# A change to a kernel

A Trainium2 kernel in raw Bass. Each change is traced through the code before it is run; then its result is given, and at the end why.

## The inputs

From the reference program:

~~~python
kernel_name = 'mk_hybrid_d1_jaxref_r8_80ab53'
~~~

The reference program's inputs, by name, type and shape:

~~~text
L0_attn_a_x: float32 [2, 1024, 128]
L0_attn_a_Wq: float32 [128, 128]
L0_attn_a_Wk: float32 [128, 128]
L0_attn_a_Wv: float32 [128, 128]
L0_attn_a_Wo: float32 [128, 128]
L0_attn_b_W_in: float32 [128, 136]
L0_attn_b_b_in: float32 [136]
L0_attn_b_W_g: float32 [136, 8]
L0_attn_b_b_g: float32 [8]
L0_attn_b_W_out: float32 [136, 128]
L0_attn_b_b_out: float32 [128]
L0_ffn_gate_w: float32 [16, 128]
L0_ffn_gate_bias: float32 [16]
L0_ffn_gate_proj: float32 [16, 176, 128]
L0_ffn_up_proj: float32 [16, 176, 128]
L0_ffn_down_proj: float32 [16, 128, 176]
L0_ffn_shared_gate_w: float32 [352, 128]
L0_ffn_shared_up_w: float32 [352, 128]
L0_ffn_shared_down_w: float32 [128, 352]
~~~

## The kernel

This version passes the check below. Parts that the changes do not touch are left out, as marked.

~~~python
import concourse.bass as bass
from concourse import mybir
from contextlib import ExitStack
P = 128
BATCH, SEQ, D = 2, 1024, 128
TILES = BATCH * SEQ // P
BT = 4
BLK = BT * P
NBLK = TILES // BT
HEADS, HD = 16, 8
E, I, NS = 16, 176, 2
GROUPS, TOPG, TOPK = 4, 2, 4
GE = E // GROUPS
HALVES = 2
EH = E // HALVES
BAND = P // EH
HU = I // BAND
EU = HALVES * HU
SHARED = I * NS
UNITS = EU + -(-SHARED // P)
HID = UNITS * P
SHARED_AT = (0, HU + 1, 2 * HU + 2)
HALF_AT = (1, HU + 2)
SD = 8
GATE_AT = 32
SMALL = GATE_AT + SD
KVW = D + HEADS
LN_EPS, DEN_EPS, TOPK_EPS, TINY = 1e-5, 1e-6, 1e-20, 1e-20
PARTS = 3
WCH = 5
PIECES = UNITS // WCH
RING = 3
EARLY = 6
LAG = 3
HBUF = 5
R_STATS, R_POW, R_Z, R_TURN, R_OUT, R_LO, R_LOGIT, R_GUARD, R_SCORE, R_TURN_CW, R_CW_OUT = 0, 1, 3, 4, 5, 6, 6, 6, 7, 22, 23
R_RANK = (8, 9, 10, 12, 13, 15, 16, 18, 19)
B_NUM, B_DEN, B_TURN, B_OUT, B_PROJ, B_SUM = 8, 9, 12, 13, 14, 15
M_TURN, M_SUM, M_STATS, M_POW, M_Z, M_TURN_Z, M_OUT = 0, 1, 2, 3, 5, 6, 7
M_GATE, M_SIG, M_SCAN, M_MIX, M_X = 9, 10, 12, 15, 16
F_FOLD, F_OUT = 17, 18
Y_OUT = LAG - 1
O_TURN, O_SUM, O_TURN2, O_SUM2 = 0, 1, 6, 7
def hybrid_kernel(nc, A, out):
    f32, f32r, bf16 = mybir.dt.float32, mybir.dt.float32r, mybir.dt.bfloat16
    ALU, ACT, AX = mybir.AluOpType, mybir.ActivationFunctionType, mybir.AxisListType
    ds = bass.ds
    ctx = ExitStack()
    with ctx:
        def sb(name, shape, dt=f32):
            return ctx.enter_context(nc.sbuf_tensor(name, shape, dt))
        def sem(name):
            return ctx.enter_context(nc.semaphore(name))
# ... lines 54 to 59 left out
        expert_of = sb("expert_of", [P, HALVES * P], bf16)
        x_tok = sb("x_tok", [P, TILES, D])
        silu_sb = sb("silu_sb", [P, 2, BLK])
        act_sb = sb("act_sb", [P, 2, BLK])
# ... lines 64 to 67 left out
        w_o = sb("w_o", [P, D])
        cos_t = sb("cos_t", [P, SEQ // P, D // 2])
        sin_t = sb("sin_t", [P, SEQ // P, 2, D // 2])
        head_mask = sb("head_mask", [P, KVW])
        rot_a = sb("rot_a", [P, 2, 2, 2, D // 2])
# ... lines 73 to 82 left out
        xcur = sb("xcur", [P, BT, D])
# ... lines 84 to 86 left out
        zr = sb("zr", [P, BT, D])
# ... lines 88 to 132 left out
        wsum = sb("wsum", [P, 4, BT])
        cw = sb("cw", [P, BT, E])
        cw_left = sb("cw_left", [P, 2, BT, E])
        cw_parts = sb("cw_parts", [P, BT, P], bf16)
        ident = sb("ident", [P, P])
        ident_bf = sb("ident_bf", [P, P], bf16)
        neg_half = sb("neg_half", [P, SEQ // P])
        class Norm:
            def __init__(self, name, n):
                self.n = n
                self.stats = sb(f"{name}_stats", [P, n, 6])
                self.mv = sb(f"{name}_mv", [P, 5, n])
                self.mean = sb(f"{name}_mean", [P, n])
                self.vpe = sb(f"{name}_vpe", [P, n])
                self.rstd = sb(f"{name}_rstd", [P, n])
                self.stats_ready, self.mv_ready = sem(f"{name}_stats_ready"), sem(f"{name}_mv_ready")
                self.vpe_ready, self.rstd_ready = sem(f"{name}_vpe_ready"), sem(f"{name}_rstd_ready")
                self.z_ready = sem(f"{name}_z_ready")
        attn_ln, route_ln, rec_ln = Norm("attn", SEQ // P), Norm("route", BT), Norm("rec", BT)
        ps = ctx.enter_context(nc.psum_tensor("ps", [P, 8, BLK], f32))
        PS_G, PS_U, PS_C, PS_Y, PS_A, PS_B = (0, 1), (2, 3), 4, 5, 6, 7
        def bank(b):
            return ps[:, b, :]
        def tiles(b):
            return ps[:, b, :].rearrange("p (t d) -> p t d", t=BT)
        fold_mix, fold_mix_s = ps[:, PS_A, 0:D], ps[0:SD + 1, PS_A, D:2 * D]
        fold_small, fold_bias = ps[:, PS_A, 2 * D:2 * D + SMALL], ps[0:SMALL, PS_A, 3 * D:3 * D + 1]
        psB_bf = ps[:, PS_B, 0:BLK // 2].bitcast(bf16)
        x_loaded = [sem(f"x_loaded{i}") for i in range(BATCH)]
        attn_loaded, const_loaded = sem("attn_loaded"), sem("const_loaded")
        piece_loaded = [sem(f"piece_loaded{i}") for i in range(RING)]
        piece_hi, piece_lo = sem("piece_hi"), sem("piece_lo")
        ident_zero, ident_ready = sem("ident_zero"), sem("ident_ready")
        z_turned, zT_ready, qkv_ready, rot_mul = sem("z_turned"), sem("zT_ready"), sem("qkv_ready"), sem("rot_mul")
        rot_ready, v_ready, qk_ready, kv_turned = sem("rot_ready"), sem("v_ready"), sem("qk_ready"), sem("kv_turned")
        qT_ready, kv_out, kv_summed, kv_ready = sem("qT_ready"), sem("kv_out"), sem("kv_summed"), sem("kv_ready")
        num_ready, den_ready, rden_ready, att_ready = sem("num_ready"), sem("den_ready"), sem("rden_ready"), sem("att_ready")
        att_turned, attT_ready, proj_ready, x_ready = sem("att_turned"), sem("attT_ready"), sem("proj_ready"), sem("x_ready")
        zr_turned, zrT_ready, xh_ready, xl_ready = sem("zr_turned"), sem("zrT_ready"), sem("xh_ready"), sem("xl_ready")
        logits_ready, logit_out, scores_ready = sem("logits_ready"), sem("logit_out"), sem("scores_ready")
        route_step = sem("route_step")
        cw_split, cw_turned, routed = sem("cw_split"), sem("cw_turned"), sem("routed")
        g_ready, u_ready, c_ready = sem("g_ready"), sem("u_ready"), sem("c_ready")
        silu_ready, act_ready, hid_ready = sem("silu_ready"), sem("act_ready"), sem("hid_ready")
        hi_ready, lo_ready, down_done, y_out = sem("hi_ready"), sem("lo_ready"), sem("down_done"), sem("y_out")
        y_turned, xcur_ready, zm_turned, zmT_ready = sem("y_turned"), sem("xcur_ready"), sem("zm_turned"), sem("zmT_ready")
        fold_ps, folded = sem("fold_ps"), sem("folded")
        gate_ps, thT_ready, scan_step, mix_ready = sem("gate_ps"), sem("thT_ready"), sem("scan_step"), sem("mix_ready")
        out_ready, out_stored = sem("out_ready"), sem("out_stored")
        block = ctx.enter_context(nc.Block())
        ATTN_IN = ("w_qkv", "w_o", "head_mask", "cos", "sin")
        CONST_IN = ("w_route", "bias_route", "tile_inner", "thr_g", "lower_g", "expert_of", "w_inT",
                    "w_inT_s", "w_in_s", "b_in", "b_in_s", "w_g", "w_g_s", "b_small_in", "w_out", "w_out_s", "keep")
        place = {"w_qkv": w_qkv, "w_o": w_o, "head_mask": head_mask, "cos": cos_t, "sin": sin_t, "w_route": w_route,
                 "bias_route": bias_route, "tile_inner": tile_inner, "thr_g": thr_g, "lower_g": lower_g,
                 "expert_of": expert_of, "w_inT": w_inT, "w_inT_s": w_inT_s, "w_in_s": w_in_s, "b_in": b_in,
                 "b_in_s": b_in_s, "w_g": w_g, "w_g_s": w_g_s, "b_small_in": b_small_in, "w_out": w_out, "w_out_s": w_out_s, "keep": keep}
        LOGIT_STEPS, ROUTE_STEPS, CW_SPLITS, MV_STEPS, SCAN_STEPS, FOLDED = 5, 35, 2 * PARTS - 1, 6, 5, 5
        FFN_BLOCKS = 2 * NBLK
        LAST_REC = NBLK + 1
        a_z, a_zT, a_bank = (z, zr, z, z), (zT, zrT, zT, zT), (0, 1, 0, 1)
        qkv_banks, q_bank, kv_bank = ((2, 3, 6, 7), (2, 3, 6, 7), (2, 3, 2, 3), (2, 3, 2, 3)), 4, 5
        def started(steps):
            return [steps, next(steps)]
        def beside(sides, u):
            for side in sides:
                while side[1] <= u:
                    side[1] = next(side[0], 2 * UNITS)
        def freed(p, u):
            return p * UNITS + u - 1 if u >= 2 else p * UNITS - u
        def product_done(p, u):
            w, through = (u - 2, p) if u >= 2 else (UNITS - 1 - u, p - 1)
            if w in SHARED_AT:
                return hid_ready, through * UNITS + w + 1
            return act_ready, through * EU + routed_units(w) + 1
        def routed_units(u):
            return u - sum(s < u for s in SHARED_AT)
        def pieces(split):
            for n in range(EARLY, 3 * PIECES):
                yield 2 * (n - EARLY)
                split(n)
        def attn_block(p):
            return p + 2
        def weight_piece(n):
            w, c = n % 3, n // 3
            return w, slice(c * WCH * P, (c + 1) * WCH * P)
        @block.sync
        def _(sp):
            x_in = A["x"].rearrange("(t p) d -> p t d", p=P)
            for i in range(BATCH):
                half = slice(i * SEQ // P, (i + 1) * SEQ // P)
                sp.dma_start(x_tok[:, half, :], x_in[:, half, :]).then_inc(x_loaded[i], 16)
            for name in ATTN_IN:
                sp.dma_start(place[name][:], A[name]).then_inc(attn_loaded, 16)
            for n in range(3 * PIECES):
                if n == RING:
                    for name in CONST_IN:
                        sp.dma_start(place[name][:], A[name]).then_inc(const_loaded, 16)
                if n >= RING:
                    sp.wait_ge(piece_lo, n - RING + 1)
                w, cols = weight_piece(n)
                sp.dma_start(stage[:, n % RING, :], A[("gate_proj", "up_proj", "down_proj")[w]][:, cols])\
                    .then_inc(piece_loaded[n % RING], 16)
            for o in range(NBLK):
                sp.wait_ge(out_ready, o + 1)
                sp.dma_start(out.rearrange("(b t p) d -> b p t d", p=P, t=BT)[o], xcur[:, :, :]).then_inc(out_stored, 16)
            sp.wait_ge(out_stored, 16 * NBLK)
        @block.gpsimd
        def _(pool):
            nc.gpsimd.memset(ident[:, :], 0.0).then_inc(ident_zero, 1)
            nc.gpsimd.memset(neg_half[:, :], -0.5)
            nc.gpsimd.memset(v_pad[:, :, :], 1.0)
            nc.gpsimd.memset(cw_parts[:, :, :], 0.0)
            nc.gpsimd.memset(stT[:, :], 1.0)
            nc.gpsimd.memset(carry[:, :], 0.0)
            pool.wait_ge(ident_zero, 1)
            nc.gpsimd.affine_select(out=ident[:, :], in_=ident[:, :], compare_op=ALU.not_equal, fill=1.0,
                                    base=0, pattern=[[-1, P]], channel_multiplier=1).then_inc(ident_ready, 1)
            def rstd(ln, k):
                pool.wait_ge(ln.vpe_ready, k + 1)
                nc.gpsimd.tensor_tensor(ln.rstd[:, :], ln.vpe[:, :], neg_half[:, 0:ln.n], ALU.pow).then_inc(ln.rstd_ready, 1)
            def rotate(a, t):
                n = a * BT + t
                pool.wait_ge(rot_mul, 2 * n + 2)
                if n >= 2:
                    pool.wait_ge(qk_ready, n - 1)
                nc.gpsimd.tensor_tensor(rot[:, t % 2, :, 0, :], rot_a[:, t % 2, :, 0, :],
                                        rot_b[:, t % 2, :, 1, :], ALU.add)
                nc.gpsimd.tensor_tensor(rot[:, t % 2, :, 1, :], rot_a[:, t % 2, :, 1, :],
                                        rot_b[:, t % 2, :, 0, :], ALU.add).then_inc(rot_ready, 1)
            def weight_lo(n):
                w, cols = weight_piece(n)
                pool.wait_ge(piece_hi, n + 1)
                nc.gpsimd.tensor_tensor(W_lo[w][:, cols], stage[:, n % RING, :], W_hi[w][:, cols].bitcast(f32),
                                        ALU.subtract).then_inc(piece_lo, 1)
            def route(r, slot):
                yield R_POW
                rstd(route_ln, r)
                yield R_LO
                pool.wait_ge(xh_ready, r + 1)
                nc.gpsimd.tensor_tensor(xl[:, ds(slot * BLK, BLK)], zrT[:, :],
                                        xh[:, ds(slot * BLK, BLK)].bitcast(f32), ALU.subtract).then_inc(xl_ready, 1)
            def recur(m):
                yield M_POW
                rstd(rec_ln, m)
            def ffn(p, sides):
                for u in range(UNITS):
                    pool.wait_ge(hi_ready, p * UNITS + u + 1)
                    nc.gpsimd.tensor_tensor(hid_lo[:, u % HBUF, :], hid_sb[:, u % 2, :],
                                            hid_hi[:, u % HBUF, :].bitcast(f32), ALU.subtract).then_inc(lo_ready, 1)
                    beside(sides, u)
            pool.wait_ge(ident_ready, 1)
            rstd(attn_ln, 0)
            rstd(attn_ln, 1)
            for a in range(2):
                for t in range(BT):
                    rotate(a, t)
            r0 = started(route(0, 0))
            weight_lo(0)
            rotate(2, 0)
            rotate(2, 1)
            weight_lo(1)
            beside([r0], R_POW)
            rotate(2, 2)
            rotate(2, 3)
            beside([r0], R_LO)
            weight_lo(2)
            weight_lo(3)
# ... lines 301 to 305 left out
            ffn(1, [started(route(2, 2))])
            with pool.Fori(2, LAST_REC + 1) as p:
                ffn(p, [started(route(p + 1, (p + 1) % NBLK)), started(recur(p - 2))])
            ffn(FFN_BLOCKS - 2, [started(route(FFN_BLOCKS - 1, NBLK - 1))])
            ffn(FFN_BLOCKS - 1, [])
        @block.scalar
        def _(act):
            def turned(a):
                act.wait_ge(z_turned, a + 1)
                nc.scalar.activation(a_zT[a][:, :], bank(a_bank[a]), ACT.Copy).then_inc(zT_ready, 1)
            def values(a, t):
                n = a * BT + t
                src = bank(qkv_banks[a][t])
                if a and t == 0:
                    act.wait_ge(kv_turned, a)
                act.wait_ge(rot_mul, 2 * n + 2)
                nc.scalar.activation(v_pad[:, t, 0:D], src[:, 2 * D:3 * D], ACT.Copy).then_inc(v_ready, 1)
                act.wait_ge(rot_ready, n + 1)
                nc.scalar.activation(qk[:, t, :, :], rot[:, t % 2, :, :, :].rearrange("p a b d -> p a (b d)"),
                                     ACT.Relu).then_inc(qk_ready, 1)
            def queries(a):
                act.wait_ge(kv_turned, a + 1)
                nc.scalar.activation(qT[:, a * BLK:(a + 1) * BLK], bank(q_bank), ACT.Copy).then_inc(qT_ready, 1)
            def weight_hi(n):
                w, cols = weight_piece(n)
                act.wait_ge(piece_loaded[n % RING], 16 * (n // RING + 1))
                nc.scalar.activation(W_hi[w][:, cols], stage[:, n % RING, :], ACT.Copy).then_inc(piece_hi, 1)
            def attend(b, attT):
                yield B_OUT
                act.wait_ge(att_turned, b + 1)
                nc.scalar.activation(attT[:, :], bank(PS_A), ACT.Copy).then_inc(attT_ready, 1)
            def route(r, slot):
                yield R_OUT
                act.wait_ge(zr_turned, r + 1)
                nc.scalar.activation(zrT[:, :], bank(PS_B), ACT.Copy).then_inc(zrT_ready, 1)
                nc.scalar.activation(xh[:, ds(slot * BLK, BLK)], bank(PS_B), ACT.Copy).then_inc(xh_ready, 1)
                yield R_SCORE
                act.wait_ge(logit_out, LOGIT_STEPS * (r + 1))
                nc.scalar.activation(silu_logit[:, :], logit[:, 1, :], ACT.Silu).then_inc(scores_ready, 1)
                yield R_CW_OUT
                act.wait_ge(cw_turned, r + 1)
                act.wait_ge(xl_ready, r + 1)
                nc.scalar.activation(cwT[:, ds(slot * BLK, BLK)], psB_bf, ACT.Copy).then_inc(routed, 1)
            def y_copy(p, turned_before):
                act.wait_ge(down_done, p * UNITS)
                if turned_before:
                    act.wait_ge(y_turned, p - 1)
                nc.scalar.activation(yT[:, :], bank(PS_Y), ACT.Copy).then_inc(y_out, 1)
            def leave(p, turned_before=True):
                yield Y_OUT
                y_copy(p, turned_before)
            def recur(m):
                yield M_OUT
                act.wait_ge(zm_turned, m + 1)
                nc.scalar.activation(zT[:, :], bank(PS_A), ACT.Copy).then_inc(zmT_ready, 1)
                yield M_SIG
                act.wait_ge(gate_ps, m + 1)
                nc.scalar.activation(thT, ps[GATE_AT:SMALL, PS_A, :], ACT.Tanh,
                                     bias=b_half[GATE_AT:SMALL, 0:1], scale=0.5).then_inc(thT_ready, 1)
            def hid_high(p, u, first):
                act.wait_ge(hid_ready, p * UNITS + u + 1)
                if not first or u >= HBUF:
                    act.wait_ge(down_done, p * UNITS + u + 1 - HBUF)
                nc.scalar.activation(hid_hi[:, u % HBUF, :], hid_sb[:, u % 2, :], ACT.Copy).then_inc(hi_ready, 1)
            def ffn(p, sides, first=False):
                for u in range(UNITS):
                    act.wait_ge(g_ready, p * UNITS + u + 1)
                    if not first or u >= 2:
                        act.wait_ge(*product_done(p, u))
                    nc.scalar.activation(silu_sb[:, u % 2, :], bank(PS_G[u % 2]), ACT.Silu).then_inc(silu_ready, 1)
                    if u >= 1:
                        hid_high(p, u - 1, first)
                    beside(sides, u)
                hid_high(p, UNITS - 1, first)
            act.wait_ge(ident_ready, 1)
            nc.scalar.activation(ident_bf[:, :], ident[:, :], ACT.Copy).then_inc(ident_ready, 1)
            turned(0)
# ... lines 383 to 398 left out
            values(2, 3)
            beside([r0], R_OUT)
            queries(2)
            beside([r0], R_SCORE)
            turned(3)
            weight_hi(2)
# ... lines 405 to 409 left out
            weight_hi(4)
            beside([b1], B_OUT)
            queries(3)
            weight_hi(5)
            beside([r0], R_CW_OUT)
            ffn(0, [started(pieces(weight_hi)), started(route(1, 1)), started(attend(attn_block(0), zT))], first=True)
            ffn(1, [started(leave(1, False)), started(route(2, 2)), started(attend(attn_block(1), zT))])
            act.wait_ge(folded, FOLDED)
            with act.Fori(2, LAST_REC + 1) as p:
                ffn(p, [started(leave(p)), started(route(p + 1, (p + 1) % NBLK)), started(recur(p - 2))])
            ffn(FFN_BLOCKS - 2, [started(leave(FFN_BLOCKS - 2)), started(route(FFN_BLOCKS - 1, NBLK - 1))])
            ffn(FFN_BLOCKS - 1, [started(leave(FFN_BLOCKS - 1))])
            y_copy(FFN_BLOCKS, True)
        @block.vector
        def _(dve):
            def norm_stats(ln, k, src):
                for t in range(ln.n):
                    nc.vector.bn_stats(ln.stats[:, t, :], src(t)).then_inc(ln.stats_ready, 1)
                stats, mv = ln.stats, ln.mv
                dve.wait_ge(ln.stats_ready, ln.n * k + ln.n)
                nc.vector.tensor_tensor(mv[:, 0, :], stats[:, :, 1], stats[:, :, 4], ALU.add).then_inc(ln.mv_ready, 1)
                nc.vector.tensor_tensor(mv[:, 1, :], stats[:, :, 1], stats[:, :, 4], ALU.subtract).then_inc(ln.mv_ready, 1)
                nc.vector.tensor_tensor(mv[:, 2, :], stats[:, :, 2], stats[:, :, 5], ALU.add).then_inc(ln.mv_ready, 1)
                dve.wait_ge(ln.mv_ready, MV_STEPS * k + 3)
                nc.vector.scalar_tensor_tensor(out=mv[:, 3, :], in0=mv[:, 1, :], scalar=0.25, in1=mv[:, 1, :],
                                               op0=ALU.mult, op1=ALU.mult).then_inc(ln.mv_ready, 1)
                nc.vector.tensor_scalar(mv[:, 4, :], mv[:, 2, :], 1.0 / D, LN_EPS, ALU.mult, ALU.add).then_inc(ln.mv_ready, 1)
                nc.vector.tensor_scalar(ln.mean[:, :], mv[:, 0, :], 0.5, None, ALU.mult).then_inc(ln.mv_ready, 1)
                dve.wait_ge(ln.mv_ready, MV_STEPS * k + 6)
                nc.vector.tensor_tensor(ln.vpe[:, :], mv[:, 3, :], mv[:, 4, :], ALU.add).then_inc(ln.vpe_ready, 1)
            def norm(ln, k, dst, src, t0=0):
                dve.wait_ge(ln.rstd_ready, k + 1)
                for t in range(BT):
                    nc.vector.tensor_scalar(dst[:, t, :], src(t), ln.mean[:, t0 + t:t0 + t + 1],
                                            ln.rstd[:, t0 + t:t0 + t + 1], ALU.subtract, ALU.mult).then_inc(ln.z_ready, 1)
            def tile_of(b):
                def src(t):
                    return x_tok[:, ds(b * BT + t, 1), :].rearrange("p t d -> p (t d)")
                return src
            def attn_stats(i):
                norm_stats(attn_ln, i, lambda t: x_tok[:, i * SEQ // P + t, :])
            def attn_norm(a):
                if a >= 2:
                    dve.wait_ge(z_turned, a if a == 3 else 1)
                norm(attn_ln, a // 2, a_z[a], lambda t: x_tok[:, a * BT + t, :], a % 2 * BT)
            def rotate(a, t):
                n, pos = a * BT + t, a % 2 * BT + t
                pst = ps[:, qkv_banks[a][t], 0:2 * D].rearrange("p (a b d) -> p a b d", a=2, b=2)
                dve.wait_ge(qkv_ready, n + 1)
                if n >= 2:
                    dve.wait_ge(rot_ready, n - 1)
                nc.vector.tensor_tensor(
                    rot_a[:, t % 2].rearrange("p a b d -> p (a b) d"), pst.rearrange("p a b d -> p (a b) d"),
                    cos_t[:, pos:pos + 1, :].to_broadcast([P, 4, D // 2]), ALU.mult).then_inc(rot_mul, 1)
                nc.vector.tensor_tensor(
                    rot_b[:, t % 2], pst,
                    sin_t[:, pos:pos + 1, :, :].to_broadcast([P, 2, 2, D // 2]), ALU.mult).then_inc(rot_mul, 1)
            def sum_kv(a):
                dve.wait_ge(kv_turned, a + 1)
                if a % 2 == 0:
                    nc.vector.tensor_copy(kv_half[:, :], ps[:, kv_bank, 0:KVW]).then_inc(kv_out, 1)
                else:
                    i = a // 2
                    dve.wait_ge(kv_out, 2 * i + 1)
                    nc.vector.tensor_tensor(kv_sum[:, :], ps[:, kv_bank, 0:KVW], kv_half[:, :], ALU.add).then_inc(kv_out, 1)
                    dve.wait_ge(kv_out, 2 * i + 2)
                    nc.vector.tensor_tensor(kv[:, i, :], kv_sum[:, :], head_mask[:, :], ALU.mult).then_inc(kv_ready, 1)
            def attend(b):
                yield B_DEN
                dve.wait_ge(num_ready, b + 1)
                nc.vector.tensor_scalar(den[:, :], ps[:, PS_B, 0:BT * HEADS], DEN_EPS, None, ALU.add).then_inc(den_ready, 1)
                dve.wait_ge(den_ready, b + 1)
                nc.vector.reciprocal(rden[:, :], den[:, :]).then_inc(rden_ready, 1)
                dve.wait_ge(rden_ready, b + 1)
                nc.vector.tensor_tensor(xcur[:, :, :].rearrange("p t (h e) -> p (t h) e", h=HEADS),
                                        bank(PS_A).rearrange("p (h e) -> p h e", e=HD),
                                        rden[:, :, None].to_broadcast([P, BT * HEADS, HD]), ALU.mult).then_inc(att_ready, 1)
                yield B_SUM
                dve.wait_ge(proj_ready, b + 1)
                nc.vector.tensor_tensor(x_tok[:, b * BT:(b + 1) * BT, :], tiles(PS_A), x_tok[:, b * BT:(b + 1) * BT, :],
                                        ALU.add).then_inc(x_ready, 1)
            def route(r, b):
                yield R_STATS
                dve.wait_ge(x_ready, r + 1)
                norm_stats(route_ln, r, tile_of(b))
                yield R_Z
                norm(route_ln, r, zr, tile_of(b))
                yield R_GUARD
                dve.wait_ge(logits_ready, r + 1)
                x = logit[:, 3, :]
                nc.vector.tensor_copy(x, ps[:, PS_B, 0:BT * E]).then_inc(logit_out, 1)
                dve.wait_ge(logit_out, LOGIT_STEPS * r + 1)
                nc.vector.scalar_tensor_tensor(out=logit[:, 0, :], in0=x, scalar=-1.0, in1=x,
                                               op0=ALU.mult, op1=ALU.min).then_inc(logit_out, 1)
                nc.vector.tensor_scalar(positive[:, :], x, 0.0, None, ALU.is_gt).then_inc(logit_out, 1)
                dve.wait_ge(logit_out, LOGIT_STEPS * r + 2)
                nc.vector.tensor_scalar(logit[:, 1, :], logit[:, 0, :], -TINY, None, ALU.min).then_inc(logit_out, 1)
                dve.wait_ge(logit_out, LOGIT_STEPS * r + 4)
                nc.vector.reciprocal(logit[:, 2, :], logit[:, 1, :]).then_inc(logit_out, 1)
                yield R_RANK[0]
                dve.wait_ge(scores_ready, r + 1)
                dve.wait_ge(logit_out, LOGIT_STEPS * (r + 1))
                done = [0]
                def step(ins):
                    done[0] += 1
                    ins.then_inc(route_step, 1)
                def after(n):
                    dve.wait_ge(route_step, r * ROUTE_STEPS + n)
                def tt(o, a, b, op):
                    step(nc.vector.tensor_tensor(o, a, b, op))
                tt(half_sig[:, 0, :], silu_logit[:, :], logit[:, 2, :], ALU.mult)
                after(1)
                tt(half_sig[:, 1, :], positive[:, :], half_sig[:, 0, :], ALU.subtract)
                after(2)
                step(nc.vector.scalar_tensor_tensor(out=scores[:, :, :].rearrange("p t e -> p (t e)"), in0=half_sig[:, 1, :],
                                                    scalar=-1.0, in1=half_sig[:, 1, :], op0=ALU.mult, op1=ALU.max))
                after(3)
                tt(sfc[:, :, :], scores[:, :, :], bias_route[:, None, :].to_broadcast([P, BT, E]), ALU.add)
# ... lines 528 to 592 left out
                step(nc.vector.tensor_reduce(wsum[:, 0, :], masked[:, :, :], AX.X, ALU.add))
                yield R_RANK[7]
                after(32)
                step(nc.vector.tensor_scalar(wsum[:, 1, :], wsum[:, 0, :], TOPK_EPS, None, ALU.add))
                after(33)
                step(nc.vector.reciprocal(wsum[:, 2, :], wsum[:, 1, :]))
                after(34)
                tt(cw[:, :, :], masked[:, :, :], wsum[:, 2, :, None].to_broadcast([P, BT, E]), ALU.mult)
                yield R_RANK[8]
                after(35)
                assert done[0] == ROUTE_STEPS
                left = cw[:, :, :]
                for part in range(PARTS):
# ... lines 606 to 608 left out
                    if part < PARTS - 1:
                        nc.vector.tensor_tensor(cw_left[:, part, :, :], left, here, ALU.subtract).then_inc(cw_split, 1)
                        dve.wait_ge(cw_split, r * CW_SPLITS + 2 * part + 2)
                        left = cw_left[:, part, :, :]
            def fold():
                yield F_OUT
                dve.wait_ge(fold_ps, 1)
                nc.vector.tensor_copy(w_mix[:, :], fold_mix).then_inc(folded, 1)
                nc.vector.tensor_tensor(w_mix_s[:, :], fold_mix_s, w_out_s[:, :], ALU.add).then_inc(folded, 1)
                nc.vector.tensor_tensor(w_small[:, :], fold_small, w_in_s[:, :], ALU.add).then_inc(folded, 1)
                nc.vector.tensor_tensor(b_small[:, :], fold_bias, b_small_in[:, :], ALU.add).then_inc(folded, 1)
                dve.wait_ge(folded, FOLDED - 1)
                nc.vector.tensor_scalar(b_half[:, :], b_small[:, :], 0.5, None, ALU.mult).then_inc(folded, 1)
            def recur(m):
                def cur(t):
                    return xcur[:, t, :]
                yield M_SUM
                dve.wait_ge(y_turned, m + 1)
                nc.vector.tensor_tensor(xcur[:, :, :], tiles(PS_A), x_tok[:, ds(m * BT, BT), :], ALU.add).then_inc(xcur_ready, 1)
                yield M_STATS
                dve.wait_ge(xcur_ready, m + 1)
                norm_stats(rec_ln, m, cur)
                yield M_Z
                norm(rec_ln, m, z, cur)
                yield M_SCAN
                dve.wait_ge(thT_ready, m + 1)
                nc.vector.tensor_scalar(gT, thT, 0.5, 0.5, ALU.mult, ALU.add).then_inc(scan_step, 1)
                nc.vector.tensor_scalar(omgT, thT, -0.5, 0.5, ALU.mult, ALU.add).then_inc(scan_step, 1)
                dve.wait_ge(scan_step, SCAN_STEPS * m + 2)
                nc.vector.scalar_tensor_tensor(out=inT, in0=ps[0:SD, PS_A, :], scalar=b_small[0:SD, 0:1], in1=omgT,
                                               op0=ALU.add, op1=ALU.mult).then_inc(scan_step, 1)
                yield M_SCAN + 1
                dve.wait_ge(scan_step, SCAN_STEPS * m + 3)
                nc.vector.tensor_tensor_scan(stT[0:SD, :], gT, inT, carry[:, 0:1], ALU.mult, ALU.add).then_inc(scan_step, 1)
                dve.wait_ge(scan_step, SCAN_STEPS * m + 4)
                nc.vector.tensor_tensor(carry[:, 0:1], stT[0:SD, BLK - 1:BLK], keep[:, ds(m, 1)], ALU.mult).then_inc(scan_step, 1)
                yield M_X
                dve.wait_ge(mix_ready, m + 1)
                nc.vector.tensor_tensor(x_tok[:, ds(m * BT, BT), :], tiles(PS_A), xcur[:, :, :], ALU.add).then_inc(x_ready, 1)
            def output(o, unit=O_SUM):
                yield unit
                dve.wait_ge(y_turned, NBLK + o + 1)
                if o:
                    dve.wait_ge(out_stored, 16 * o)
                nc.vector.tensor_tensor(xcur[:, :, :], tiles(PS_A), x_tok[:, o * BT:(o + 1) * BT, :], ALU.add)\
                    .then_inc(out_ready, 1)
            def ffn(p, sides, first=False):
                for u in range(UNITS):
                    n = p * UNITS + u
                    if u >= 1 and u - 1 not in SHARED_AT:
                        if u - 1 in HALF_AT:
                            dve.wait_ge(c_ready, HALVES * p + HALF_AT.index(u - 1) + 1)
                        dve.wait_ge(act_ready, p * EU + routed_units(u))
                        if not first or u >= 3:
                            dve.wait_ge(lo_ready, freed(p, u - 1))
                        nc.vector.tensor_tensor(hid_sb[:, (u - 1) % 2, :], bank(PS_C), act_sb[:, (u - 1) % 2, :],
                                                ALU.mult).then_inc(hid_ready, 1)
                    dve.wait_ge(silu_ready, n + 1)
                    dve.wait_ge(u_ready, n + 1)
                    if u not in SHARED_AT:
                        if not first or u >= 2:
                            dve.wait_ge(hid_ready, freed(p, u))
                        dst, told = act_sb, act_ready
                    else:
                        if not first or u >= 2:
                            dve.wait_ge(lo_ready, freed(p, u))
                        dst, told = hid_sb, hid_ready
                    nc.vector.tensor_tensor(dst[:, u % 2, :], bank(PS_U[u % 2]), silu_sb[:, u % 2, :], ALU.mult).then_inc(told, 1)
                    beside(sides, u)
            dve.wait_ge(x_loaded[0], 16)
# ... lines 679 to 686 left out
            rotate(1, 0)
            rotate(1, 1)
            sum_kv(0)
            rotate(1, 2)
            rotate(1, 3)
            attn_norm(2)
            sum_kv(1)
            r0, b0, b1 = started(route(0, 0)), started(attend(0)), started(attend(1))
            beside([b0], B_DEN)
            rotate(2, 0)
            rotate(2, 1)
            beside([b0], B_SUM)
            beside([r0], R_STATS)
            rotate(2, 2)
            rotate(2, 3)
            beside([r0], R_Z)
            attn_norm(3)
            sum_kv(2)
            dve.wait_ge(const_loaded, 16 * len(CONST_IN))
            dve.wait_ge(ident_ready, 1)
            beside([r0], R_RANK[1])
            rotate(3, 0)
            rotate(3, 1)
            beside([r0], R_RANK[2])
            rotate(3, 2)
            rotate(3, 3)
            beside([b1], B_DEN)
            beside([r0], R_RANK[4])
            sum_kv(3)
            beside([r0], R_RANK[-1])
            beside([b1], B_SUM)
            ffn(0, [started(route(1, 1)), started(attend(attn_block(0)))], first=True)
            ffn(1, [started(route(2, 2)), started(attend(attn_block(1))), started(fold())])
            dve.wait_ge(folded, FOLDED)
            with dve.Fori(2, LAST_REC + 1) as p:
                ffn(p, [started(route(p + 1, (p + 1) % NBLK)), started(recur(p - 2))])
# ... lines 723 to 726 left out
        def _(pe):
            def turn(dst_bank, src):
                for t in range(BT):
                    last = nc.tensor.transpose(ps[:, dst_bank, t * P:(t + 1) * P], src(t), ident[:, :])
                return last
            def attn_turn(a):
                pe.wait_ge(attn_ln.z_ready, BT * (a + 1))
                turn(a_bank[a], lambda t: a_z[a][:, t, :]).then_inc(z_turned, 1)
            def attn_qkv(a, t):
                n = a * BT + t
                if t == 0:
                    pe.wait_ge(zT_ready, a + 1)
                if n >= BT:
                    pe.wait_ge(v_ready, n - 3 if a < 2 else n - 1)
                nc.tensor.matmul(ps[:, qkv_banks[a][t], 0:3 * D], a_zT[a][:, t * P:(t + 1) * P], w_qkv[:, :],
                                 start=True, stop=True).then_inc(qkv_ready, 1)
# ... lines 743 to 756 left out
            def attend(b, attT):
# ... lines 758 to 770 left out
                pe.wait_ge(att_ready, b + 1)
                turn(PS_A, lambda t: xcur[:, t, :]).then_inc(att_turned, 1)
                yield B_PROJ
                pe.wait_ge(attT_ready, b + 1)
# ... lines 775 to 777 left out
                last.then_inc(proj_ready, 1)
            def route(r, beside_done=None, first=False):
                yield R_TURN
                pe.wait_ge(route_ln.z_ready, BT * (r + 1))
                if not first:
                    pe.wait_ge(routed, r)
                turn(PS_B, lambda t: zr[:, t, :]).then_inc(zr_turned, 1)
                yield R_LOGIT
                pe.wait_ge(zrT_ready, r + 1)
                pe.wait_ge(xh_ready, r + 1)
                for t in range(BT):
                    last = nc.tensor.matmul(ps[:, PS_B, t * E:(t + 1) * E], zrT[:, t * P:(t + 1) * P], w_route[:, :],
                                            start=True, stop=True)
                last.then_inc(logits_ready, 1)
                yield R_TURN_CW
                pe.wait_ge(cw_split, (r + 1) * CW_SPLITS)
                if beside_done:
                    pe.wait_ge(*beside_done)
                for t in range(BT):
                    last = nc.tensor.transpose(psB_bf[:, t * P:(t + 1) * P], cw_parts[:, t, :], ident_bf[:, :])
                last.then_inc(cw_turned, 1)
            def fold():
                yield F_FOLD
                pe.wait_ge(x_ready, attn_block(1) + 1)
                nc.tensor.matmul(fold_mix, w_inT[:, :], w_out[:, :], start=True, stop=True)
                nc.tensor.matmul(fold_mix_s, b_in[:, :], w_out[:, :], start=True, stop=True)
                nc.tensor.matmul(fold_small, w_inT[:, :], w_g[:, :], start=True, stop=False)
                nc.tensor.matmul(fold_small, w_inT_s[:, :], w_g_s[:, :], start=False, stop=True)
                nc.tensor.matmul(fold_bias, w_g[:, :], b_in[:, SD:SD + 1], start=True, stop=False)
                nc.tensor.matmul(fold_bias, w_g_s[:, :], b_in_s[:, :], start=False, stop=True).then_inc(fold_ps, 1)
            def recur(m):
                yield M_TURN
                pe.wait_ge(y_out, m + 1)
                pe.wait_ge(x_ready, NBLK + m)
                turn(PS_A, lambda t: yT[:, t * P:(t + 1) * P]).then_inc(y_turned, 1)
                yield M_TURN_Z
                pe.wait_ge(rec_ln.z_ready, BT * (m + 1))
                turn(PS_A, lambda t: z[:, t, :]).then_inc(zm_turned, 1)
                yield M_GATE
                pe.wait_ge(zmT_ready, m + 1)
                nc.tensor.matmul(ps[0:SMALL, PS_A, :], w_small[:, :], zT[:, :], start=True, stop=True).then_inc(gate_ps, 1)
                yield M_MIX
                pe.wait_ge(scan_step, SCAN_STEPS * (m + 1))
                for t in range(BT):
                    cols = slice(t * P, (t + 1) * P)
                    nc.tensor.matmul(ps[:, PS_A, cols], zT[:, cols], w_mix[:, :], start=True, stop=False)
                    last = nc.tensor.matmul(ps[:, PS_A, cols], stT[:, cols], w_mix_s[:, :], start=False, stop=True)
                last.then_inc(mix_ready, 1)
            def output(o, unit=O_TURN):
                yield unit
                pe.wait_ge(y_out, NBLK + o + 1)
                if o:
                    pe.wait_ge(out_ready, o)
                else:
                    pe.wait_ge(x_ready, FFN_BLOCKS)
                turn(PS_A, lambda t: yT[:, t * P:(t + 1) * P]).then_inc(y_turned, 1)
            def times(dst, w, cols, hi, lo, start, stop):
                nc.tensor.matmul(dst, W_hi[w][:, cols], hi, start=start, stop=False)
                nc.tensor.matmul(dst, W_hi[w][:, cols], lo, start=False, stop=False)
                return nc.tensor.matmul(dst, W_lo[w][:, cols], hi, start=False, stop=stop)
            def down(u, seen):
                pe.wait_ge(lo_ready, seen)
                times(bank(PS_Y), 2, slice(u * P, (u + 1) * P), hid_hi[:, u % HBUF, :], hid_lo[:, u % HBUF, :],
                      u == 0, u == UNITS - 1).then_inc(down_done, 1)
            def ffn(p, slot, sides, first=False):
                blk = ds(slot * BLK, BLK)
                pe.wait_ge(xl_ready, p + 1)
                for u in range(UNITS):
                    cols = slice(u * P, (u + 1) * P)
                    if first and u % WCH == 0:
                        pe.wait_ge(piece_lo, 3 * (u // WCH + 1))
                    if not first or u >= 2:
                        pe.wait_ge(silu_ready, freed(p, u))
                    times(bank(PS_G[u % 2]), 0, cols, xh[:, blk], xl[:, blk], True, True).then_inc(g_ready, 1)
                    if u in HALF_AT:
                        half = HALF_AT.index(u)
                        if half == 0:
                            pe.wait_ge(routed, p + 1)
                        if half or not first:
                            pe.wait_ge(hid_ready, p * UNITS + u - 1 if half else p * UNITS - 1)
                        nc.tensor.matmul(bank(PS_C), expert_of[:, half * P:(half + 1) * P], cwT[:, blk],
                                         start=True, stop=True).then_inc(c_ready, 1)
                    if not first or u >= 2:
                        pe.wait_ge(*product_done(p, u))
                    times(bank(PS_U[u % 2]), 1, cols, xh[:, blk], xl[:, blk], True, True).then_inc(u_ready, 1)
                    if u == LAG and not first:
                        pe.wait_ge(y_out, p)
                    if u >= LAG or not first:
                        down((u - LAG) % UNITS, p * UNITS + u - LAG + 1)
                    beside(sides, u)
# ... lines 868 to 901 left out
            ffn(1, 1, [started(route(2, (den_ready, 4))), started(attend(attn_block(1), zT)), started(fold())])
            pe.wait_ge(folded, FOLDED)
            with pe.Fori(2, LAST_REC + 1) as p:
                ffn(p, p % NBLK, [started(route(p + 1)), started(recur(p - 2))])
# ... lines 906 to 910 left out
def kernel(**inputs):
# ... lines 912 to 918 left out
    def units(routed, shared):
        halves = routed.reshape(HALVES, EH, HU, BAND, D).transpose(0, 2, 1, 3, 4).reshape(HALVES, HU * P, D)
        full = np.zeros((HID, D), np.float32)
        for half in range(HALVES):
            at = HALF_AT[half] * P
            full[at:at + HU * P] = halves[half]
        for i, u in enumerate(SHARED_AT):
            rows = shared[i * P:(i + 1) * P]
            full[u * P:u * P + rows.shape[0]] = rows
        return full
    def beside_zeros(a, at, columns):
        full = np.zeros((a.shape[0], columns), np.float32)
        full[:, at:at + a.shape[1]] = a
        return full
# ... lines 933 to 939 left out
    cos = np.tile(np.cos(ang).astype(np.float32), (1, HEADS)).reshape(SEQ // P, P, D // 2).transpose(1, 0, 2)
    sin = np.tile(np.sin(ang).astype(np.float32), (1, HEADS)).reshape(SEQ // P, P, D // 2).transpose(1, 0, 2)
# ... lines 942 to 978 left out
    for name, a in rows.items():
        a = np.ascontiguousarray(a)
        arrays[f"{name}_dram"] = a
        args[name] = nc.dram_tensor(f"{name}_dram", a.shape, _mybir.dt.from_np(a.dtype), kind="ExternalInput").ap()
    out = nc.dram_tensor("out_dram", (BATCH * SEQ, D), _mybir.dt.float32, kind="ExternalOutput").ap()
# ... lines 984 to 987 left out
~~~

## The check

Each version is built for the chip and then run in the instruction-level simulator with its race detector on. The run must end, and the outputs must be finite and agree with the reference within bounds. A version can fail by a data race, a semaphore race, a deadlock, NaN or inf, wrong values, a read of memory that it has not written, or a refusal by the build. The simulator fills memory that was never written with NaN and refuses most reads of bytes that still belong to an earlier tile. The race detector takes semaphore waits and drains, with what follows from them, as order. Queue order serves between TensorE's matmuls and transposes, except in the row-tile case below; on another engine it does not order a compute instruction's write after an earlier compute instruction's read, whatever the distance. It also counts as data races, when nothing orders them, two engines on one PSUM bank and 32-partition quadrant, reads included; two matmuls from different row tiles of one tiling mode into one bank and quadrant; and two Pool instructions in which different Q7 cores both read or both write the same 16 partitions, the cores being counted from each operand's start partition. A wait on an engine's compute instruction covers its earlier compute instructions. Most reads of SBUF or PSUM bytes last written under another tensor's name are refused, padding included.

## Change 1, to the kernel above

~~~diff
--- before.py
+++ after.py
@@ -33,11 +33,11 @@
 EARLY = 6
 LAG = 3
 HBUF = 5
-R_STATS, R_POW, R_Z, R_TURN, R_OUT, R_LO, R_LOGIT, R_GUARD, R_SCORE, R_TURN_CW, R_CW_OUT = 0, 1, 3, 4, 5, 6, 6, 6, 7, 22, 23
-R_RANK = (8, 9, 10, 12, 13, 15, 16, 18, 19)
-B_NUM, B_DEN, B_TURN, B_OUT, B_PROJ, B_SUM = 8, 9, 12, 13, 14, 15
-M_TURN, M_SUM, M_STATS, M_POW, M_Z, M_TURN_Z, M_OUT = 0, 1, 2, 3, 5, 6, 7
-M_GATE, M_SIG, M_SCAN, M_MIX, M_X = 9, 10, 12, 15, 16
+R_STATS, R_MV, R_POW, R_Z, R_TURN, R_OUT, R_LO, R_LOGIT, R_GUARD, R_SCORE = 0, 1, 1, 3, 5, 6, 6, 7, 7, 8
+R_RANK, R_TURN_CW, R_CW_OUT = (9, 10, 11, 12, 14, 15, 16, 18, 20), 22, 23
+B_NUM, B_DEN, B_TURN, B_OUT, B_PROJ, B_SUM = 9, 10, 12, 13, 14, 15
+M_TURN, M_SUM, M_STATS, M_MV, M_POW, M_Z, M_TURN_Z, M_OUT = 1, 2, 5, 6, 6, 8, 9, 10
+M_GATE, M_SIG, M_SCAN, M_MIX, M_X = 11, 12, (13, 17, 19), 21, 22
 F_FOLD, F_OUT = 17, 18
 Y_OUT = LAG - 1
 O_TURN, O_SUM, O_TURN2, O_SUM2 = 0, 1, 6, 7
@@ -142,7 +142,8 @@
                 self.n = n
                 self.stats = sb(f"{name}_stats", [P, n, 6])
                 self.mv = sb(f"{name}_mv", [P, 5, n])
-                self.mean = sb(f"{name}_mean", [P, n])
+                self.neg_mean = sb(f"{name}_neg_mean", [P, n])
+                self.shift = sb(f"{name}_shift", [P, n])
                 self.vpe = sb(f"{name}_vpe", [P, n])
                 self.rstd = sb(f"{name}_rstd", [P, n])
                 self.stats_ready, self.mv_ready = sem(f"{name}_stats_ready"), sem(f"{name}_mv_ready")
@@ -176,7 +177,7 @@
         silu_ready, act_ready, hid_ready = sem("silu_ready"), sem("act_ready"), sem("hid_ready")
         hi_ready, lo_ready, down_done, y_out = sem("hi_ready"), sem("lo_ready"), sem("down_done"), sem("y_out")
         y_turned, xcur_ready, zm_turned, zmT_ready = sem("y_turned"), sem("xcur_ready"), sem("zm_turned"), sem("zmT_ready")
-        fold_ps, folded = sem("fold_ps"), sem("folded")
+        fold_ps, folded, shift_ready = sem("fold_ps"), sem("folded"), sem("shift_ready")
         gate_ps, thT_ready, scan_step, mix_ready = sem("gate_ps"), sem("thT_ready"), sem("scan_step"), sem("mix_ready")
         out_ready, out_stored = sem("out_ready"), sem("out_stored")
         block = ctx.enter_context(nc.Block())
@@ -275,6 +276,9 @@
             def recur(m):
                 yield M_POW
                 rstd(rec_ln, m)
+                pool.wait_ge(rec_ln.rstd_ready, m + 1)
+                nc.gpsimd.tensor_tensor(rec_ln.shift[:, :], rec_ln.neg_mean[:, :], rec_ln.rstd[:, :], ALU.mult)\
+                    .then_inc(shift_ready, 1)
             def ffn(p, sides):
                 for u in range(UNITS):
                     pool.wait_ge(hi_ready, p * UNITS + u + 1)
@@ -355,6 +359,11 @@
                 yield Y_OUT
                 y_copy(p, turned_before)
             def recur(m):
+                yield M_Z
+                act.wait_ge(shift_ready, m + 1)
+                for t in range(BT):
+                    nc.scalar.activation(z[:, t, :], xcur[:, t, :], ACT.Identity, bias=rec_ln.shift[:, t:t + 1],
+                                         scale=rec_ln.rstd[:, t:t + 1]).then_inc(rec_ln.z_ready, 1)
                 yield M_OUT
                 act.wait_ge(zm_turned, m + 1)
                 nc.scalar.activation(zT[:, :], bank(PS_A), ACT.Copy).then_inc(zmT_ready, 1)
@@ -422,9 +431,10 @@
             y_copy(FFN_BLOCKS, True)
         @block.vector
         def _(dve):
-            def norm_stats(ln, k, src):
+            def norm_stats(ln, src):
                 for t in range(ln.n):
                     nc.vector.bn_stats(ln.stats[:, t, :], src(t)).then_inc(ln.stats_ready, 1)
+            def norm_mv(ln, k):
                 stats, mv = ln.stats, ln.mv
                 dve.wait_ge(ln.stats_ready, ln.n * k + ln.n)
                 nc.vector.tensor_tensor(mv[:, 0, :], stats[:, :, 1], stats[:, :, 4], ALU.add).then_inc(ln.mv_ready, 1)
@@ -434,20 +444,21 @@
                 nc.vector.scalar_tensor_tensor(out=mv[:, 3, :], in0=mv[:, 1, :], scalar=0.25, in1=mv[:, 1, :],
                                                op0=ALU.mult, op1=ALU.mult).then_inc(ln.mv_ready, 1)
                 nc.vector.tensor_scalar(mv[:, 4, :], mv[:, 2, :], 1.0 / D, LN_EPS, ALU.mult, ALU.add).then_inc(ln.mv_ready, 1)
-                nc.vector.tensor_scalar(ln.mean[:, :], mv[:, 0, :], 0.5, None, ALU.mult).then_inc(ln.mv_ready, 1)
+                nc.vector.tensor_scalar(ln.neg_mean[:, :], mv[:, 0, :], -0.5, None, ALU.mult).then_inc(ln.mv_ready, 1)
                 dve.wait_ge(ln.mv_ready, MV_STEPS * k + 6)
                 nc.vector.tensor_tensor(ln.vpe[:, :], mv[:, 3, :], mv[:, 4, :], ALU.add).then_inc(ln.vpe_ready, 1)
-            def norm(ln, k, dst, src, t0=0):
+            def norm(ln, k, dst, src, t0=0, which=range(BT)):
                 dve.wait_ge(ln.rstd_ready, k + 1)
-                for t in range(BT):
-                    nc.vector.tensor_scalar(dst[:, t, :], src(t), ln.mean[:, t0 + t:t0 + t + 1],
-                                            ln.rstd[:, t0 + t:t0 + t + 1], ALU.subtract, ALU.mult).then_inc(ln.z_ready, 1)
+                for t in which:
+                    nc.vector.tensor_scalar(dst[:, t, :], src(t), ln.neg_mean[:, t0 + t:t0 + t + 1],
+                                            ln.rstd[:, t0 + t:t0 + t + 1], ALU.add, ALU.mult).then_inc(ln.z_ready, 1)
             def tile_of(b):
                 def src(t):
                     return x_tok[:, ds(b * BT + t, 1), :].rearrange("p t d -> p (t d)")
                 return src
             def attn_stats(i):
-                norm_stats(attn_ln, i, lambda t: x_tok[:, i * SEQ // P + t, :])
+                norm_stats(attn_ln, lambda t: x_tok[:, i * SEQ // P + t, :])
+                norm_mv(attn_ln, i)
             def attn_norm(a):
                 if a >= 2:
                     dve.wait_ge(z_turned, a if a == 3 else 1)
@@ -491,9 +502,13 @@
             def route(r, b):
                 yield R_STATS
                 dve.wait_ge(x_ready, r + 1)
-                norm_stats(route_ln, r, tile_of(b))
+                norm_stats(route_ln, tile_of(b))
+                yield R_MV
+                norm_mv(route_ln, r)
                 yield R_Z
-                norm(route_ln, r, zr, tile_of(b))
+                norm(route_ln, r, zr, tile_of(b), which=range(BT // 2))
+                yield R_Z + 1
+                norm(route_ln, r, zr, tile_of(b), which=range(BT // 2, BT))
                 yield R_GUARD
                 dve.wait_ge(logits_ready, r + 1)
                 x = logit[:, 3, :]
@@ -620,24 +635,23 @@
                 dve.wait_ge(folded, FOLDED - 1)
                 nc.vector.tensor_scalar(b_half[:, :], b_small[:, :], 0.5, None, ALU.mult).then_inc(folded, 1)
             def recur(m):
-                def cur(t):
-                    return xcur[:, t, :]
                 yield M_SUM
                 dve.wait_ge(y_turned, m + 1)
                 nc.vector.tensor_tensor(xcur[:, :, :], tiles(PS_A), x_tok[:, ds(m * BT, BT), :], ALU.add).then_inc(xcur_ready, 1)
                 yield M_STATS
                 dve.wait_ge(xcur_ready, m + 1)
-                norm_stats(rec_ln, m, cur)
-                yield M_Z
-                norm(rec_ln, m, z, cur)
-                yield M_SCAN
+                norm_stats(rec_ln, lambda t: xcur[:, t, :])
+                yield M_MV
+                norm_mv(rec_ln, m)
+                yield M_SCAN[0]
                 dve.wait_ge(thT_ready, m + 1)
                 nc.vector.tensor_scalar(gT, thT, 0.5, 0.5, ALU.mult, ALU.add).then_inc(scan_step, 1)
                 nc.vector.tensor_scalar(omgT, thT, -0.5, 0.5, ALU.mult, ALU.add).then_inc(scan_step, 1)
+                yield M_SCAN[1]
                 dve.wait_ge(scan_step, SCAN_STEPS * m + 2)
                 nc.vector.scalar_tensor_tensor(out=inT, in0=ps[0:SD, PS_A, :], scalar=b_small[0:SD, 0:1], in1=omgT,
                                                op0=ALU.add, op1=ALU.mult).then_inc(scan_step, 1)
-                yield M_SCAN + 1
+                yield M_SCAN[2]
                 dve.wait_ge(scan_step, SCAN_STEPS * m + 3)
                 nc.vector.tensor_tensor_scan(stT[0:SD, :], gT, inT, carry[:, 0:1], ALU.mult, ALU.add).then_inc(scan_step, 1)
                 dve.wait_ge(scan_step, SCAN_STEPS * m + 4)
@@ -696,10 +710,10 @@
             rotate(2, 0)
             rotate(2, 1)
             beside([b0], B_SUM)
-            beside([r0], R_STATS)
+            beside([r0], R_MV)
             rotate(2, 2)
             rotate(2, 3)
-            beside([r0], R_Z)
+            beside([r0], R_Z + 1)
             attn_norm(3)
             sum_kv(2)
             dve.wait_ge(const_loaded, 16 * len(CONST_IN))
~~~

### Trace

1. The hunks, in order.
   - Constants: new R_*, B_*, M_* units; new `R_MV` and `M_MV`; `M_SCAN` becomes a triple.
   - `Norm`: `mean` becomes `neg_mean`; `shift` [P, n] is added.
   - Semaphores: `shift_ready` is added.
   - Pool `recur`: waits for its own `rstd_ready`, then writes `rec_ln.shift`.
   - ACT `recur`: a first stage at `M_Z` writes `z` from `xcur`, with four increments of `rec_ln.z_ready`.
   - DVE `norm_stats`/`norm_mv`: split in two; `norm` adds `neg_mean` and takes `which`.
   - DVE `route`: stages at `R_MV`, `R_Z`, `R_Z + 1`.
   - DVE `recur`: loses its norm; the scan has three stages.
   - DVE preamble: `beside` limits become `R_MV` and `R_Z + 1`.

2. Constants. The R tuple has ten names and ten values: STATS 0, MV 1, POW 1, Z 3, TURN 5, OUT 6, LO 6, LOGIT 7, GUARD 7, SCORE 8. R_RANK has nine entries. HU = 176/16 = 11, EU = 22, and 352 shared rows need 3 units, so UNITS = 25. The last labels, `R_CW_OUT` 23 and `M_X` 22, lie below 25, so every generator ends inside its `ffn`.

3. Arithmetic. `neg_mean` is `mv[:, 0] * -0.5`, where `mv[:, 0]` is the sum of two half means. Then `(x + neg_mean) * rstd` equals the old subtract form. It is still the sixth `mv_ready` step, so MV_STEPS = 6 and the wait for `6k + 6` before `vpe` hold. On ACT, `Identity` gives x*rstd + shift with shift = neg_mean*rstd. The same value follows up to fp32 rounding. The Trainium skill gives scale and bias as per-partition [128,1] operands applied as one multiply-add before the lookup, so both operands are legal. All operands of the Pool multiply are in SBUF.

4. Is `neg_mean` complete when Pool reads it? `rstd(rec_ln, m)` waits for `vpe_ready` m+1, and DVE issues `vpe` only after all six mv steps. `rstd` is waited for by `pool.wait_ge(rec_ln.rstd_ready, m + 1)`. Both Pool instructions start at partition 0, and the wait stands between them. ACT's wait on `shift_ready` m+1 covers `shift`, the earlier `rstd`, and `xcur`, since DVE waited for `xcur_ready` before bn_stats. Every first read has a writer under the same name.

5. What orders the next block's overwrites, now that DVE no longer waits for `rec_ln.rstd_ready`? For m = 0, DVE ends with `dve.wait_ge(mix_ready, m + 1)`. Backward from it: PE's mix waits for scan steps 5; the scan waits for `thT_ready`; ACT's tanh follows `gate_ps`; the gate follows `zmT_ready`; that follows `zm_turned`; PE waits for `z_ready` 4 from all four ACT norms; those follow `shift_ready`. So DVE's m = 1 writes of `xcur`, stats, mv, `neg_mean` and `vpe` follow the ACT and Pool reads. Pool's m = 1 writes of `rstd` and `shift` follow `vpe_ready` 2, hence the same wait. This closes the dropped wait for m = 1 to 3.

6. Is `z` safe with ACT as its writer? Its last earlier writer is DVE in `attn_norm(3)`, read by PE for `z_turned` 4. ACT's `turned(3)` waits for `z_turned` 4, and PE's transposes follow `attn_ln.z_ready` 16, so both old accesses precede. At m = 1, ACT has waited for `zm_turned` 1. `rec_ln.z_ready` is now raised by ACT alone, 4 per block; PE waits for 4, 8, 12, 16. No second engine can meet the count. At the far end, `output(0)` writes `xcur` after `y_turned` 5, whose transposes wait for `x_ready` 8. That follows recur(3)'s final mix.

7. Can the stages deadlock at p = 2, m = 0?
   - PE turns yT at unit 1, needing `y_out` 1 (from ffn(1)) and `x_ready` 4. ACT's `y_copy(2)` at unit 2 waits for `y_turned` 1 and `down_done` 50; PE's downs of 22, 23, 24 come in its units 0 to 2. PE waits for `y_out` 2 only at unit 3.
   - DVE sums at 2, stats at 5, mv at 6.
   - Pool at 6 first needs hi of unit 6. ACT makes it in unit 7 from `hid_ready` of unit 6, which DVE gives in unit 7, so mv has been issued.
   - Pool's same slot runs `R_LO` first, needing `xh_ready` from ACT at 6; ACT needs PE's turn at 5; PE needs DVE's zr at 4. Those need Pool's `rstd` at 1, whose hi of unit 1 ACT makes in unit 2 from DVE's unit 2. No cycle.
   - ACT norms at 8 after Pool's 6; PE turns z at 9; ACT copies at 10.

8. The remainder of that trip: PE gate 11, ACT tanh 12, DVE scan 13, 17, 19, PE mix 21, DVE `M_X` 22. Before PE's side at 21 it needs silu and product of unit 19 and lo of unit 18. DVE's side at 19 needs nothing later than `thT_ready` and its own steps. DVE at 13 blocks on ACT's 12, whose own unit needs hid of unit 11, given by DVE in unit 12. Each of these stages waits on an earlier slot of another engine or on its own engine's steps. A middle trip, p = 3, only shifts the counts; at p = 5 (m = 3) `x_ready` reaches 8 at 22 and ffn(6)'s output finds it.

9. PS_A across the longer stages. Could PE write the bank while another engine reads? Between turn of y and turn of z stands DVE's sum, covered by the `xcur_ready` wait and on through to `z_ready`. The gate waits for ACT's copy. DVE's `inT` read waits for tanh through `thT_ready`; mix waits for all five scan steps. The next turn at p = 3 waits for `x_ready` 5, which is `M_X`. At m = 0, `folded` 5 ends the fold's reads. Each hand-over of the bank has a wait.

10. Routing. Does the split norm disturb `z_ready`? `range(0, 2)` and `range(2, 4)` raise 2 + 2, and PE waits for 4(r+1). Both calls wait for `rstd_ready` r+1. The next overwrite of `zr` and of route's `neg_mean` follows `logits_ready`, which follows PE's turn. On PS_B, turn 5, copies 6, logits 7 and guard 7 keep their waits; cw splits end at 20, the turn is at 22, the copy at 23.

11. First blocks. `B_NUM` moves from 8 to 9, `B_DEN` from 9 to 10; the guard is at 7. DVE runs `R_RANK[1]` before `B_DEN` at 10, route coming first in the list, the same pairing as 9 and 9 before. Rank waits on ACT's silu at 8, not on attend. ACT's out copy 13, PE's turn 12, proj 14 and DVE's sum 15 do not move. PE's wait at the head of `attend`, in a left-out part, is not visible.

12. DVE preamble. `beside([r0], R_MV)` runs stats and mv before `rotate(2, 2)`, so Pool's `rstd(route)`, placed after `rotate(2, 1)`, finds its `vpe`. `beside([r0], R_Z + 1)` runs both norm halves, as the former single stage did. The limits R_RANK[1], [2], [4] cut at 10, 11, 14, the same stages as before. PE's preamble is left out in part.

13. Weighing. No fault was met. Growth is a few dozen bytes per partition and one semaphore. The riskiest new access is ACT's write of `z` and read of `xcur` and `rec_ln` data while DVE no longer waits for the norm. It is closed by `pe.wait_ge(rec_ln.z_ready, BT * (m + 1))` leading to DVE's `mix_ready` wait. What stays open is the unprinted `attend` and PE preamble, and the small rounding change. The forecast is a pass.

Verdict before the run: it passes the check (chance of passing: 86 in 100).

### Result

The version passed the check.

## Why change 1 passed

A near version deadlocked:

~~~text
DeadlockException: Deadlock detected!
simulate(): machine quiescent with 25 timeline(s) still parked — deadlock:
  core 0 I-1784: parked on SemWait { wait: SyncWait { sync_type: semaphore, id: 133, ant_name: Some("kv_turned"), wait_mode: sem_ge_imm, wait_value: Some(3), wait_reg: None }, receive_overhead_ns: 7 }
  core 0 I-182: parked on SemWait { wait: SyncWait { sync_type: semaphore, id: 148, ant_name: Some("xh_ready"), wait_mode: sem_ge_imm, wait_value: Some(1), wait_reg: None }, receive_overhead_ns: 35 }
[cut]
~~~

From that version to this one:

~~~diff
--- before.py
+++ after.py
@@ -711,8 +711,8 @@
             rotate(2, 1)
             beside([b0], B_SUM)
-            beside([r0], R_STATS)
+            beside([r0], R_MV)
             rotate(2, 2)
             rotate(2, 3)
-            beside([r0], R_Z)
+            beside([r0], R_Z + 1)
             attn_norm(3)
             sum_kv(2)
~~~

The easiest place to break was the DVE preamble, because the route norm became two stages. `yield R_Z` norms tiles 0 and 1, and `yield R_Z + 1` norms tiles 2 and 3. By the code, `beside` resumes a generator only `while side[1] <= u`, so a limit of `R_Z` (3) stops before label 4. `beside([r0], R_Z + 1)` runs both halves, and `route_ln.z_ready` reaches the 4 that PE awaits in `pe.wait_ge(route_ln.z_ready, BT * (r + 1))`.

The near version stopped at `R_Z`. DVE raised two counts and went on through `attn_norm(3)` to `sum_kv(2)`, whose `dve.wait_ge(kv_turned, a + 1)` is the parked wait for 3. Without `zr` turned, ACT cannot raise `xh_ready`. The wait for `xh_ready` 1 is likely Pool's in its `R_LO` stage. That PE stood at the `zr` turn ahead of the third kv turn is likely, since its preamble is left out.

The other edited line, `R_STATS` to `R_MV`, closes no printed cycle: the mv stage would still run under the limit 3, and `rotate(2, 2)` and `rotate(2, 3)` wait only for `rot_ready` 9 and 10 and for `qkv_ready` 11 and 12, none of which waits in the printed code for the mv stage. That edit alone was not run.

In the loop, the DVE norm at 4 precedes PE's turn at 5, and ACT's `z` reaches DVE again through `mix_ready`.

On a chip. No chip run of this version is shown, and a pass in the simulator leaves that open.

The trace in hindsight. The forecast was right. Step 12 decided it: `beside([r0], R_Z + 1)` "runs both norm halves", which is the line the near version lacked; step 10 counted the 2 + 2 increments against PE's 4. Step 12 did not go on to say what a limit of `R_Z` would do.

Steps 11 and 12 left PE's `attend` head and preamble open, and step 13 left the rounding change open. The passing run settles these for the simulator and its bounds only.

To carry over. When a stage of a generator driven by unit limits is split in two, recheck every hand-placed limit outside the main loop, since a limit equal to the first label leaves the second half unissued while another engine waits for the full count.
